# A change to a kernel

A Trainium2 kernel in Tile for eight cores. Each change is traced through the code before it is run; then its result is given, and at the end why.

## The reference

~~~python
import numpy as np
import jax
import jax.numpy as jnp
def _softmax(x, axis=-1):
    return jax.nn.softmax(x, axis=axis)
def _gelu(x):
    return jax.nn.gelu(x, approximate=True)
def _silu(x):
    return jax.nn.silu(x)
def _sigmoid(x):
    return jax.nn.sigmoid(x)
def _layernorm(x, axis=-1, eps=1e-05):
    m = jnp.mean(x, axis=axis, keepdims=True)
    v = jnp.var(x, axis=axis, keepdims=True)
    return (x - m) / jnp.sqrt(v + eps)
def _scatter_add(tgt, idx, src, axis=0):
    return tgt.at[idx].add(src)
def _segment_sum(src, seg, n):
    return jax.ops.segment_sum(src, seg, n)
kernel_name = 'mk_recurrent_d1_jaxref_r4_b4a310'
def setup_float32(seed: int=0):
    np.random.seed(seed)
    _w = jnp.asarray
    def _L0_attn_setup():
        import jax, jax.numpy as jnp
        import numpy as np
        import math
        D_MODEL = 512
        NUM_HEADS = 16
        D_K = D_MODEL // NUM_HEADS
        SEQ_LEN = 512
        THETA = 10000.0
        BATCH = 2
        def _rope(t):
            S = t.shape[-2]
            dk = t.shape[-1]
            inv_freq = jnp.exp(-math.log(THETA) * jnp.arange(0, dk, 2, dtype=jnp.float32) / dk)
            pos = jnp.arange(S, dtype=jnp.float32)
            freqs = pos[:, None] * inv_freq[None, :]
            cos = jnp.cos(freqs)
            sin = jnp.sin(freqs)
            t1 = t[..., ::2]
            t2 = t[..., 1::2]
            rot = jnp.stack([t1 * cos - t2 * sin, t1 * sin + t2 * cos], axis=-1)
            return rot.reshape(t.shape)
        key = jax.random.key(0)
        ks = jax.random.split(key, 5)
        std = (2.0 / (D_MODEL + D_MODEL)) ** 0.5
        return {'x': jax.random.normal(ks[0], (BATCH, SEQ_LEN, D_MODEL), dtype=jnp.float32), 'Wq': jax.random.normal(ks[1], (D_MODEL, D_MODEL), dtype=jnp.float32) * std, 'Wk': jax.random.normal(ks[2], (D_MODEL, D_MODEL), dtype=jnp.float32) * std, 'Wv': jax.random.normal(ks[3], (D_MODEL, D_MODEL), dtype=jnp.float32) * std, 'Wo': jax.random.normal(ks[4], (D_MODEL, D_MODEL), dtype=jnp.float32) * std}
    _L0_attn_in = _L0_attn_setup()
    def _L0_ffn_setup():
        import jax, jax.numpy as jnp
        import numpy as np
        EPS = 1e-06
        Q_B = 128.0
        def layer_norm(x):
            mean = jnp.mean(x, axis=-1, keepdims=True)
            var = jnp.var(x, axis=-1, keepdims=True)
            return (x - mean) / jnp.sqrt(var + EPS)
        def absmax_quant(x):
            gamma = jnp.max(jnp.abs(x), axis=-1, keepdims=True)
            x_hat = jnp.clip(x * Q_B / gamma, -Q_B + EPS, Q_B - EPS)
            return x_hat * gamma / Q_B
        def ternarize_weights(w):
            gamma = jnp.mean(jnp.abs(w))
            return jnp.sign(jnp.round(w / (gamma + EPS))) * gamma
        def bitlinear(x, w):
            xn = layer_norm(x)
            x_hat = xn + jax.lax.stop_gradient(absmax_quant(xn) - xn)
            w_hat = w + jax.lax.stop_gradient(ternarize_weights(w) - w)
            return jnp.einsum('bsd,od->bso', x_hat, w_hat)
        key = jax.random.key(0)
        k1, k2, k3 = jax.random.split(key, 3)
        B, S, D = (4, 512, 512)
        x = jax.random.normal(k1, (B, S, D), dtype=jnp.float32)
        w_fc = jax.random.normal(k2, (4 * D, D), dtype=jnp.float32) / np.sqrt(D)
        w_proj = jax.random.normal(k3, (D, 4 * D), dtype=jnp.float32) / np.sqrt(4 * D)
        return {'x': x, 'w_fc': w_fc, 'w_proj': w_proj}
    _L0_ffn_in = _L0_ffn_setup()
    _d = {'L0_attn_x': _L0_attn_in['x'], 'L0_attn_Wq': _L0_attn_in['Wq'], 'L0_attn_Wk': _L0_attn_in['Wk'], 'L0_attn_Wv': _L0_attn_in['Wv'], 'L0_attn_Wo': _L0_attn_in['Wo'], 'L0_ffn_w_fc': _L0_ffn_in['w_fc'], 'L0_ffn_w_proj': _L0_ffn_in['w_proj']}
    _x0 = _d['L0_attn_x']
    _d['L0_attn_x'] = jax.random.normal(jax.random.fold_in(jax.random.key(0), 1), (8, 512, 512), dtype=_x0.dtype)
    del _x0
    return _d
def reference_float32(L0_attn_x, L0_attn_Wq, L0_attn_Wk, L0_attn_Wv, L0_attn_Wo, L0_ffn_w_fc, L0_ffn_w_proj):
    def _L0_attn_ref(x, Wq, Wk, Wv, Wo):
        import jax, jax.numpy as jnp
        import numpy as np
        import math
        D_MODEL = 512
        NUM_HEADS = 16
        D_K = D_MODEL // NUM_HEADS
        SEQ_LEN = 512
        THETA = 10000.0
        BATCH = 2
        def _rope(t):
            S = t.shape[-2]
            dk = t.shape[-1]
            inv_freq = jnp.exp(-math.log(THETA) * jnp.arange(0, dk, 2, dtype=jnp.float32) / dk)
            pos = jnp.arange(S, dtype=jnp.float32)
            freqs = pos[:, None] * inv_freq[None, :]
            cos = jnp.cos(freqs)
            sin = jnp.sin(freqs)
            t1 = t[..., ::2]
            t2 = t[..., 1::2]
            rot = jnp.stack([t1 * cos - t2 * sin, t1 * sin + t2 * cos], axis=-1)
            return rot.reshape(t.shape)
        B, S, D = x.shape
        H, dk = (NUM_HEADS, D // NUM_HEADS)
        def split_heads(t):
            return t.reshape(B, S, H, dk).transpose(0, 2, 1, 3)
        q = split_heads(x @ Wq.T)
        k = split_heads(x @ Wk.T)
        v = split_heads(x @ Wv.T)
        q = _rope(q)
        k = _rope(k)
        scores = jnp.einsum('bhqd,bhkd->bhqk', q, k) / math.sqrt(dk)
        causal = jnp.tril(jnp.ones((S, S), dtype=bool))
        scores = jnp.where(causal[None, None], scores, -jnp.inf)
        attn = jax.nn.softmax(scores, axis=-1)
        ctx = jnp.einsum('bhqk,bhkd->bhqd', attn, v)
        ctx = ctx.transpose(0, 2, 1, 3).reshape(B, S, D)
        return ctx @ Wo.T
    def _L0_ffn_ref(x, w_fc, w_proj):
        import jax, jax.numpy as jnp
        import numpy as np
        EPS = 1e-06
        Q_B = 128.0
        def layer_norm(x):
            mean = jnp.mean(x, axis=-1, keepdims=True)
            var = jnp.var(x, axis=-1, keepdims=True)
            return (x - mean) / jnp.sqrt(var + EPS)
        def absmax_quant(x):
            gamma = jnp.max(jnp.abs(x), axis=-1, keepdims=True)
            x_hat = jnp.clip(x * Q_B / gamma, -Q_B + EPS, Q_B - EPS)
            return x_hat * gamma / Q_B
        def ternarize_weights(w):
            gamma = jnp.mean(jnp.abs(w))
            return jnp.sign(jnp.round(w / (gamma + EPS))) * gamma
        def bitlinear(x, w):
            xn = layer_norm(x)
            x_hat = xn + jax.lax.stop_gradient(absmax_quant(xn) - xn)
            w_hat = w + jax.lax.stop_gradient(ternarize_weights(w) - w)
            return jnp.einsum('bsd,od->bso', x_hat, w_hat)
        h = bitlinear(x, w_fc)
        h = jax.nn.gelu(h, approximate=False)
        return bitlinear(h, w_proj)
    x = L0_attn_x
    xn = _layernorm(x, axis=-1)
    s = _L0_attn_ref(xn, L0_attn_Wq, L0_attn_Wk, L0_attn_Wv, L0_attn_Wo)
    g = _silu(_L0_ffn_ref(xn, L0_ffn_w_fc, L0_ffn_w_proj))
    x = x + s * g
    return x
_drawn_inputs = setup_float32
def setup_float32(seed=0):
    import zlib
    import numpy as np
    out = dict(_drawn_inputs(seed))
    spreads = {}
    factors = {}
    for name, (base, spread) in spreads.items():
        noise = np.random.default_rng([zlib.crc32(name.encode()), seed]).standard_normal(out[name].shape)
        drawn = base * np.exp(spread * noise) if base else spread * noise
        out[name] = jnp.asarray(drawn.astype(out[name].dtype))
    for name, factor in factors.items():
        out[name] = (out[name] * factor).astype(out[name].dtype)
    return out
def setup_inputs():
    return {k: jnp.asarray(v).astype(jnp.bfloat16) for k, v in setup_float32(0).items()}
def reference(**inputs):
    out = reference_float32(**{k: v.astype(jnp.float32) for k, v in inputs.items()})
    return jax.tree.map(lambda v: v.astype(jnp.bfloat16), out)
~~~

## The kernel

This version passes the check below. Parts that the changes do not touch are left out, as marked.

~~~python
import math
import ml_dtypes
import numpy as np
from concourse import bass, mybir
from concourse.libnrt import PhysicalAddress, get_dma_mask_from_physical, logical_to_physical_core_id
BF = mybir.dt.bfloat16
F32 = mybir.dt.float32
ALU = mybir.AluOpType
ACTF = mybir.ActivationFunctionType
AX = mybir.AxisListType
CORES = ("core_a", "core_b", "hbm")
def input_shard_spec():
    return {
        "L0_attn_x": (CORES, None, None),
        "L0_attn_Wk": (("core_a", "core_b"), "hbm"),
        "L0_attn_Wv": (CORES, None),
        "L0_attn_Wo": (CORES, None),
        "L0_ffn_w_fc": (CORES, None),
        "L0_ffn_w_proj": (None, CORES),
    }
def _consts():
    p = np.arange(128)
    t = np.arange(512)
    j = (p % 32) // 2
    inv = np.exp(-math.log(10000.0) * (2.0 * j) / 32.0)
    ang = t[None, :] * inv[:, None]
    sign = np.where(p % 2 == 0, -1.0, 1.0)[:, None]
    table = np.concatenate([np.cos(ang), np.sin(ang) * sign], axis=1)
    return np.eye(128).astype(ml_dtypes.bfloat16), table.astype(ml_dtypes.bfloat16)
def kernel(tc, ins, outs):
    nc = tc.nc
    out = outs[0]
    S = 512
    ET = mybir.EngineType
# ... lines 35 to 41 left out
    with (
# ... lines 43 to 45 left out
        tc.tile_pool(name="rows", bufs=1, space=bass.MemoryType.DRAM) as rows,
# ... lines 47 to 49 left out
    ):
        ident = big.tile([128, 128], BF, name="ident")
        x_sb = big.tile([128, 4, S], BF, name="x_sb")
        wq_sb = big.tile([128, 4, 512], BF, name="wq_sb")
        wk_sb = big.tile([128, 256], BF, name="wk_sb")
        allK = big.tile([128, 8, 2, 128], BF, name="allK")
        vo_sb = big.tile([128, 512], BF, name="vo_sb")
        allVO = big.tile([128, 8, 4, 128], BF, name="allVO")
        fc_sb = big.tile([128, 2, 512], BF, name="fc_sb")
        pj_sb = big.tile([128, 4, 256], BF, name="pj_sb")
        cst = big.tile([128, 1024], BF, name="cst")
        cos = cst[:, 0:512]
        sin = cst[:, 512:1024]
        safe = big.tile([128, 8, 64], BF, name="safe")
        part_all = big.tile([128, 8, 2], F32, name="part_all")
        allF = big.tile([128, 8, 1024], BF, name="allF")
        allP = big.tile([128, 8, 1028], BF, name="allP")
        ev = [big.tile([128, 8, 512], BF, name="ev%d" % i) for i in range(3)]
        evh = [big.tile([128, 8, 256], BF, name="evh%d" % i) for i in range(2)]
        nc.scalar.preload_act_table_set("gelu_and_others")
        for tt in range(4):
            nc.sync.dma_start(out=x_sb[:, tt, :], in_=x_d[:, tt, :])
        nc.sync.dma_start(out=ident[:], in_=id_d[:, :])
        nc.sync.dma_start(out=wq_sb[:, 0:2], in_=wq_d[:, 0:2])
        nc.sync.dma_start(out=wk_sb[:], in_=ins["L0_attn_Wk"][:, :])
        nc.sync.dma_start(out=wq_sb[:, 2:4], in_=wq_d[:, 2:4])
        nc.sync.dma_start(out=fc_sb[:], in_=fc_d)
        nc.sync.dma_start(out=pj_sb[:], in_=pj_d)
        nc.sync.dma_start(out=vo_sb[0:64, :], in_=ins["L0_attn_Wv"][:, :])
        nc.sync.dma_start(out=vo_sb[64:128, :], in_=ins["L0_attn_Wo"][:, :])
        nc.sync.dma_start(out=cst[:], in_=cst_d[:, :])
        for e in evh:
            nc.vector.memset(e[:].rearrange("p r f -> p (r f)").bitcast(F32), 0.0)
        zero = big.tile([128, 128], BF, name="zero")
        nc.gpsimd.memset(zero[:], 0.0)
        mhalf = big.tile([128, 4], F32, name="mhalf")
        nc.gpsimd.memset(mhalf[:], -0.5)
        ones_f = big.tile([128, 128], F32, name="ones_f")
        nc.gpsimd.memset(ones_f[:], 1.0)
        ones_b = big.tile([128, 128], BF, name="ones_b")
        nc.gpsimd.memset(ones_b[:], 1.0)
        v_sb = big.tile([128, 4, 16, 33], BF, name="v_sb")
        nc.gpsimd.memset(v_sb[:, :, :, 32:33], 1.0)
        nc.gpsimd.memset(ev[2][:].rearrange("p r f -> p (r f)").bitcast(F32), 0.0)
        with (
            tc.collective(
                replica_groups=[list(range(8))],
                shared_outs=[part_all[:], safe[:], allK[:], allVO[:], allF[:], allP[:]] + [e[:] for e in ev + evh],
                sems=11,
            ) as cc,
            tc.manual_schedule(engines={ET.PE, ET.Activation, ET.DVE, ET.Pool}),
        ):
            sems = cc.sems
            def gather(k, dst, src):
                inc = cc.remote_dma_broadcast_einops(dst, src, remote_sem=sems[k], repeat="R p f -> S p R f")
                cc.wait_inc(sems[k], inc, acquire=[dst])
            stats = big.tile([128, 4, 6], F32, name="stats")
            mv = big.tile([128, 4, 2], F32, name="mv")
            ve2 = big.tile([128, 4], F32, name="ve2")
            rstd2 = big.tile([128, 4], F32, name="rstd2")
            ve1 = big.tile([128, 4], F32, name="ve1")
            rstd1 = big.tile([128, 4], F32, name="rstd1")
            cfac = big.tile([128, 4], F32, name="cfac")
            xf = big.tile([128, 4, S], BF, name="xf")
            xfT = big.tile([128, 4, S], BF, name="xfT")
            wTq = big.tile([128, 4, 512], BF, name="wTq")
            def ln_stats(tt):
                nc.vector.bn_stats(stats[:, tt, :], x_sb[:, tt, :])
            def ln_moments(tt):
                nc.vector.bn_aggr(mv[:, tt, :], stats[:, tt, :])
            def ln_scale(a, b):
                nc.vector.tensor_scalar(ve2[:, a:b], mv[:, a:b, 1], 1.0 + 1e-6, 1e-11, ALU.mult, ALU.add)
                nc.gpsimd.tensor_tensor(rstd2[:, a:b], ve2[:, a:b], mhalf[:, a:b], ALU.pow)
            def ln_apply(tt):
                nc.vector.tensor_scalar(xf[:, tt, :], x_sb[:, tt, :], mv[:, tt, 0:1], rstd2[:, tt : tt + 1], ALU.subtract, ALU.mult)
            def xf_transpose(tt, pt):
                for ic in range(4):
                    nc.tensor.transpose(pt[:, ic, :], xf[:, tt, ic * 128 : (ic + 1) * 128], ident[:])
            def w_transpose(src, half):
                pt = ps_mm.tile([128, 4, 256], BF, name="m%d" % half)
                for o in range(2):
                    for ic in range(4):
                        nc.tensor.transpose(pt[:, ic, o * 128 : (o + 1) * 128], src[:, half * 2 + o, ic * 128 : (ic + 1) * 128], ident[:])
                return pt
            def tok(tt):
                return slice(tt * 128, (tt + 1) * 128)
            def split(col, name):
                hi = big.tile([128, 4], BF, name=name + "_hi")
                lo = big.tile([128, 4], BF, name=name + "_lo")
                nc.vector.tensor_copy(hi[:], col[:])
                nc.vector.tensor_tensor(lo[:], col[:], hi[:], ALU.subtract)
                return hi, lo
            def row_broadcast(ps, parts):
                for k in range(4):
                    for j, part_k in enumerate(parts):
                        nc.tensor.matmul(ps[:, k * 128 : (k + 1) * 128], part_k[:, k : k + 1].to_broadcast([128, 128]), ident[:], start=j == 0, stop=j == 1)
            warm = ps_s.tile([128, 2, 512], F32, name="s")
# ... lines 147 to 166 left out
            def rope_cos(raw):
                qc = work.tile([128, 2, 512], BF, name="qc")
                for k in range(2):
                    nc.gpsimd.tensor_tensor(qc[:, k, :], raw[:, k, :], cosc[:], ALU.mult)
                return qc
            swap = [i ^ 1 for i in range(32)]
            def rope_sin(w, c0, raw, qc):
                sh = pp.tile([128, 2, 512], BF, name="pe")
                nc.vector.stream_shuffle(sh[:].rearrange("p a b -> p (a b)").bitcast(F32), raw[:].rearrange("p a b -> p (a b)").bitcast(F32), swap)
                qs = pp.tile([128, 2, 512], BF, name="pe")
                for k in range(2):
                    nc.vector.tensor_tensor(qs[:, k, :], sh[:, k, :], sinc[:], ALU.mult)
                nc.vector.tensor_tensor(qkT[:, w, c0 : c0 + 2, :], qc[:], qs[:], ALU.add)
            tot = big.tile([128, 2], F32, name="tot")
            gam = big.tile([128, 2], F32, name="gam")
            thr = big.tile([128, 2], F32, name="thr")
            nthr = big.tile([128, 2], F32, name="nthr")
            mineF = big.tile([128, 1024], BF, name="mineF")
            mineP = big.tile([128, 1028], BF, name="mineP")
            def thresholds():
                nc.vector.tensor_reduce(tot[:], part_all[:].rearrange("p r f -> p f r"), AX.X, ALU.add)
                nc.vector.tensor_scalar(nthr[:], tot[:], -0.5 / 1048576.0, -0.5e-6, ALU.mult, ALU.add)
                nc.vector.tensor_scalar(thr[:], tot[:], 0.5 / 1048576.0, 0.5e-6, ALU.mult, ALU.add)
                nc.vector.tensor_scalar(gam[:], tot[:], 1.0 / 1048576.0, None, ALU.mult)
            def ternary(t, k):
                neg = work.tile([128, 1024], BF, name="scr")
                pos = work.tile([128, 1024], BF, name="scr")
                nc.vector.tensor_scalar(neg[:], fpT[:, k, :], nthr[:, k : k + 1], None, ALU.is_lt)
                nc.vector.tensor_scalar(pos[:], fpT[:, k, :], thr[:, k : k + 1], None, ALU.is_gt)
                nc.vector.tensor_tensor(t, pos[:], neg[:], ALU.subtract)
            def values_of(tt):
                ps = ps_mm.tile([128, 512], F32, name="m%d" % (tt % 2))
                for ic in range(4):
                    nc.tensor.matmul(ps[:], xfT[:, ic, tok(tt)], allVO[:, :, ic, 0:64], start=ic == 0, stop=ic == 3)
                nc.scalar.activation(v_sb[:, tt, :, 0:32], ps[:].rearrange("p (h d) -> p h d", h=16), ACTF.Copy, scale=cfac[:, tt : tt + 1])
            def qk(w, c0, banks=None):
                ps = [b[:] for b in banks] if banks else ps_s.tile([128, 2, 512], F32, name="s")
# ... lines 204 to 209 left out
                raw = work.tile([128, 2, 512], BF, name="raw", bufs=3)
# ... lines 211 to 216 left out
            def run(gen):
                for raw in gen:
                    pass
                return raw
            qkT = big.tile([128, 2, 4, S], BF, name="qkT")
            part = big.tile([128, 2], F32, name="part")
            mineK = big.tile([128, 256], BF, name="mineK")
            mineVO = big.tile([128, 512], BF, name="mineVO")
            partm = big.tile([128, 2], F32, name="partm")
            fpT = big.tile([128, 2, 1024], BF, name="fpT")
            cosc = big.tile([128, 512], BF, name="cosc")
            sinc = big.tile([128, 512], BF, name="sinc")
            wqa = w_transpose(wq_sb, 0)
            nc.scalar.copy(wTq[:, :, 0:128], wqa[:, :, 0:128])
            kp = ps_av.tile([128, 2, 128], BF, name="av")
# ... lines 232 to 236 left out
            xp = [ps_av.tile([128, 4, 128], BF, name="av")]
            xf_transpose(0, xp[0])
            nc.scalar.copy(xfT[:, :, tok(0)], xp[0][:])
            xp.append(ps_av.tile([128, 4, 128], BF, name="av"))
            xf_transpose(1, xp[1])
            nc.scalar.copy(xfT[:, :, tok(1)], xp[1][:])
            xp.append(ps_s.tile([128, 4, 128], BF, name="s"))
            rawT = ps_s.tile([128, 2, 1024], BF, name="s")
# ... lines 245 to 249 left out
            xp.append(ps_av.tile([128, 4, 128], BF, name="av"))
# ... lines 251 to 257 left out
            vop = ps_av.tile([128, 4, 128], BF, name="av")
# ... lines 259 to 263 left out
            scr = work.tile([128, 1024], BF, name="scr")
# ... lines 265 to 269 left out
            cb = ps_av.tile([128, 512], F32, name="av")
            row_broadcast(cb, cparts)
            gp = ps_av.tile([128, 512], F32, name="av")
# ... lines 273 to 278 left out
            raw_q1 = run(qk(0, 2, [ps_mm.tile([128, 512], F32, name="m%d" % k) for k in range(2)]))
# ... lines 280 to 297 left out
            hT = big.tile([128, 16, S], BF, name="hT")
            sums = {}
            def up(r):
                ps = ps_s.tile([128, 2, 512], F32, name="s")
                for fo in range(2):
                    for ic in range(4):
                        o = ic * 256 + fo * 128
                        nc.tensor.matmul(ps[:, fo, :], allF[:, r, o : o + 128], xfT[:, ic, :], start=ic == 0, stop=ic == 3)
                h = hT[:, 2 * r : 2 * r + 2, :]
                nc.scalar.activation(h, ps[:], ACTF.Gelu, scale=gam[:, 0:1])
                sums[r] = [None, None]
                if r < 7:
                    hidden_sum(r)
                    hidden_square(r)
                    hidden_square_sum(r)
                if 1 <= r < 6:
                    for a, b in zip(sums[r - 1], sums[r]):
                        nc.vector.tensor_tensor(b[:], a[:], b[:], ALU.add)
            def hidden_sum(r):
                h1 = work.tile([128, S], BF, name="h1", bufs=3)
                nc.gpsimd.tensor_tensor(h1[:], hT[:, 2 * r, :], hT[:, 2 * r + 1, :], ALU.add)
                sums[r][0] = h1
            def hidden_square(r):
                sq = work.tile([128, 2, S], BF, name="sq")
                h = hT[:, 2 * r : 2 * r + 2, :]
                nc.vector.tensor_tensor(sq[:], h, h, ALU.mult)
                sums[r][1] = sq
            def hidden_square_sum(r):
                sq = sums[r][1]
                h2 = work.tile([128, S], BF, name="h2", bufs=3)
                nc.vector.tensor_tensor(h2[:], sq[:, 0, :], sq[:, 1, :], ALU.add)
                sums[r][1] = h2
            def hidden_stats(r, ks):
                for k in ks:
                    for tt in range(4):
                        nc.tensor.matmul(st_ps[:, k, tt : tt + 1], sums[r][k][:, tok(tt)], ones_b[:, 0:1], start=False, stop=r == 7, skip_group_check=True)
            for r in range(8):
                up(r)
                if r == 1:
                    rc = ps_mm.tile([128, 4], F32, name="m0")
                    for oc in range(4):
                        for fo in range(2):
                            o = fo * 512 + oc * 128
                            nc.tensor.matmul(rc[:, oc : oc + 1], mineP[:, o : o + 128], ones_b[:, 0:1], start=fo == 0, stop=fo == 1)
                    nc.vector.tensor_copy(mineP[:, 1024:1028], rc[:])
                    gather(2, allP[:], mineP[:])
                    st_ps = ps_av.tile([128, 2, 4], F32, name="av")
                    nc.tensor.matmul(st_ps[:].rearrange("p a b -> p (a b)"), zero[:], zero[:, 0:8], start=True, stop=False, skip_group_check=True)
                if r == 7:
                    hidden_stats(5, (0, 1))
                if r == 5:
                    rcs = big.tile([128, 4], F32, name="rcs")
                    nc.vector.tensor_reduce(rcs[:], allP[:, :, 1024:1028].rearrange("p r f -> p f r"), AX.X, ALU.add)
                    line = rows.tile([4, 128], F32, name="rcs_line")
                    rs = big.tile([128, 512], F32, name="rs")
                    nc.sync.dma_start(out=line[:, :].rearrange("k p -> p k"), in_=rcs[:])
                    nc.sync.dma_start(out=rs[:], in_=line[:, :].rearrange("k p -> (k p)").partition_broadcast(128))
            inv_sqrt = 1.0 / math.sqrt(32.0)
            order = [0, 2, 3, 1]
            groups = {0: [4], 1: [2, 2], 2: [1, 1, 1, 1], 3: [1, 1, 1, 1]}
            units = [(qt, sum(groups[qt][:k]), nh) for qt in order for k, nh in enumerate(groups[qt])]
            rec_all = big.tile([128, 64], F32, name="rec_all")
            first = [sum(nh * 4 for _, _, nh in units[:u]) for u in range(len(units))]
# ... lines 361 to 366 left out
            nm = big.tile([128, 4], F32, name="nm")
            hs = big.tile([128, 4], F32, name="hs")
            ps_of = {}
            down_ps = {}
            def scores(u):
                qt, c0, nh = units[u]
                n = qt + 1
                ps = [ps_s.tile([128, 2, 512], F32, name="s") for _ in range(2)]
# ... lines 375 to 386 left out
            def exps(u, half):
                qt, c0, nh = units[u]
                n = qt + 1
                pe = pp.tile([128, 2, nh, n, 128], BF, name="pe")
                nc.scalar.activation(
                    pe[:].rearrange("p b c k q -> p b (c k q)"), ps_of[u][half][:, :, 0 : nh * n * 128], ACTF.Exp, scale=inv_sqrt
                )
                pes[u, half] = pe
            def causal(u, half):
                qt, c0, nh = units[u]
                pe = pes[u, half]
                nc.gpsimd.affine_select(
                    pe[:, :, :, qt, :], pe[:, :, :, qt, :],
                    pattern=[[0, 2], [0, nh], [1, 128]], compare_op=ALU.is_ge, fill=0.0, base=0, channel_multiplier=-1,
                )
            def values(u, part, half):
# ... lines 403 to 405 left out
                if half == 0:
                    ctxs[u, part] = ps_av.tile([128, nc2, 4, 33], F32, name="av")
                av = ctxs[u, part]
                pe = pes[u, half]
                for j in (2 * half, 2 * half + 1):
                    for ci in range(nc2):
                        h = (c0 + part * 2 + ci) * 4 + j
                        for kc in range(n):
                            nc.tensor.matmul(av[:, ci, j, :], pe[:, j % 2, part * 2 + ci, kc, :], v_sb[:, kc, h, :], start=kc == 0, stop=kc == n - 1)
            def normalise(u, part):
                nc2 = min(units[u][2], 2)
                av = ctxs[u, part]
                ctx = work.tile([128, nc2, 4, 32], BF, name="ctx", bufs=4)
                rec = recs[u][:, part * 2 : part * 2 + nc2]
                nc.vector.reciprocal(rec, av[:, :, :, 32:33])
                nc.vector.tensor_tensor(ctx[:], av[:, :, :, 0:32], rec.to_broadcast([128, nc2, 4, 32]), ALU.mult)
                ctxs[u, part] = ctx
            def flip(u, part):
                nc2 = min(units[u][2], 2)
                ctx = ctxs.pop((u, part))
                ct = ps_av.tile([128, nc2, 128], BF, name="av")
                for ci in range(nc2):
                    nc.tensor.transpose(ct[:, ci, :], ctx[:, ci].rearrange("p a b -> p (a b)"), ident[:])
                ctxTs[u, part] = ct
            def keep(u, part):
                ct = ctxTs[u, part]
                ctxT = work.tile([128, min(units[u][2], 2), 128], BF, name="ctxT", bufs=4)
                nc.vector.tensor_copy(ctxT[:], ct[:])
                ctxTs[u, part] = ctxT
            def wo(u, part, ci):
                qt, c0, nh = units[u]
                ctxT = ctxTs[u, part]
                c = c0 + part * 2 + ci
                if c == 0:
                    pos[qt] = ps_mm.tile([128, 512], F32, name="m1")
                po = pos[qt]
                if qt == order[3] and c == 3:
                    for k in range(2):
                        nc.tensor.matmul(po[:, k * 256 : k * 256 + 256], ctxT[:, ci, :], allVO[:, k * 4 : k * 4 + 4, c, 64:128], start=False, stop=True, skip_group_check=True)
                else:
                    nc.tensor.matmul(po[:], ctxT[:, ci, :], allVO[:, :, c, 64:128], start=c == 0, stop=c == 3, skip_group_check=True)
            def down(i):
                k, c = divmod(i, 16)
                qt = order[k]
                if c == 0:
                    down_ps[k] = ps_mm.tile([128, 512], F32, name="m0")
                nc.tensor.matmul(down_ps[k][:], hT[:, c, tok(qt)], allP[:, c // 2, (c % 2) * 512 : (c % 2) * 512 + 512], start=c == 0, stop=c == 15)
            us, ths, hus = {}, {}, {}
            whole = slice(0, 512)
            def column_half(k):
                return slice(k * 256, k * 256 + 256)
            def once(table, k, dtype, name, bufs=2):
                if k not in table:
                    table[k] = work.tile([128, 512], dtype, name=name, bufs=bufs)
                return table[k]
            def drain(k, cols=whole):
                u = once(us, k, F32, "u")
                qt = order[k]
                nc.vector.scalar_tensor_tensor(u[:, cols], rs[:, cols], nm[:, qt : qt + 1], down_ps[k][:, cols], ALU.mult, ALU.add)
            def squash(k, cols=whole):
                th = once(ths, k, F32, "th")
                nc.scalar.activation(th[:, cols], us[k][:, cols], ACTF.Tanh, scale=hs[:, order[k] : order[k] + 1])
            def halve(k, cols=whole):
                hu = once(hus, k, BF, "hu")
                nc.vector.tensor_scalar(hu[:, cols], us[k][:, cols], hs[:, order[k] : order[k] + 1], None, ALU.mult)
            def gate(k, cols=whole):
                g = once(gates, order[k], BF, "g", 4)
                nc.vector.scalar_tensor_tensor(g[:, cols], ths[k][:, cols], 1.0, hus[k][:, cols], ALU.add, ALU.mult)
            sgs = {}
            def gated(k):
                qt = order[k]
                sgs[k] = work.tile([128, 512], BF, name="sg")
                nc.vector.tensor_tensor(sgs[k][:], pos[qt][:], gates[qt][:], ALU.mult)
            def residual(k):
                qt = order[k]
                sg = sgs[k]
                y = work.tile([128, 512], BF, name="y")
                nc.vector.tensor_tensor(y[:], sg[:], x_sb[:, qt, :], ALU.add)
                sgs[k] = y
            def publish(k):
                qt = order[k]
                if k == 2:
                    send([(sgs[k][:], ev[k], sems[3 + k])])
                else:
                    gather(3 + k, ev[k][:], sgs[k][:])
                nc.sync.dma_start(out=out[:, tok(qt), :].rearrange("r p d -> p r d"), in_=ev[k][:])
            yh = {}
            sgh = {}
            def finish_gate(k):
                cols = column_half(k)
                sgh[k] = work.tile([128, 256], BF, name="sgh")
                nc.vector.tensor_tensor(sgh[k][:], pos[order[3]][:, cols], gates[order[3]][:, cols], ALU.mult)
            def finish_half(k):
                yh[k] = work.tile([128, 256], BF, name="yh")
                nc.vector.tensor_tensor(yh[k][:], sgh[k][:], x_sb[:, order[3], column_half(k)], ALU.add)
            def send(pieces):
                for arm in tc.SwitchCoreId([ET.Pool], n=512):
                    node, base = arm.pa.node_id, arm.logical - arm.logical % 8
                    cores = [logical_to_physical_core_id(base + r, node, trn_type="TRN2") for r in range(8)]
                    masks = [get_dma_mask_from_physical(c, cores[0]) for c in cores]
                    to, me = PhysicalAddress.from_phys(cores[0]), arm.logical % 8
                    for src, dst, sem in pieces:
                        cc.remote_dma(dst[:, me, :], src, remote_sem=sem, pid=to.pnc, routing_id=to.rid, dma_engine_mask=masks[me])
                    if me == 0:
                        for src, dst, sem in pieces:
                            cc.wait_inc(sem, sum(bin(m).count("1") for m in masks), acquire=[dst[:]])
            good = big.tile([128, 1], mybir.dt.int32, name="good")
            same = big.tile([128, 64], BF, name="same")
            def check_sums():
                inside = big.tile([128, 64], BF, name="inside")
                nc.gpsimd.tensor_scalar(inside[:], rec_all[:], 1e-25, None, ALU.is_ge)
                nc.gpsimd.tensor_scalar(same[:], rec_all[:], 1e25, None, ALU.is_le)
                nc.gpsimd.tensor_tensor(same[:], inside[:], same[:], ALU.mult)
            def share_check():
                gather(10, safe[:], same[:])
            def total_good():
                cp = ps_s.tile([128, 2, 512], F32, name="s")
                nc.tensor.matmul(cp[:, 0, :], ones_b[:], safe[:].rearrange("p r f -> p (r f)"), start=True, stop=True)
                total = big.tile([128, 1], F32, name="total")
                junk = work.tile([128, 512], BF, name="y")
                nc.scalar.activation(junk[:], cp[:, 0, :], ACTF.Copy, accum_out=total[:])
                nc.scalar.copy(good[:], total[:])
            def send_last():
                send([(yh[0][:], evh[0], sems[6]), (yh[1][:], evh[1], sems[9])])
                for k in range(2):
                    nc.sync.dma_start(out=out[:, tok(order[3]), k * 256 : k * 256 + 256].rearrange("r p d -> p r d"), in_=evh[k][:])
            def norm_mean():
                nc.vector.tensor_scalar(nm[:], st_ps[:, 0, :], -1.0 / 2048.0, None, ALU.mult)
            hv = big.tile([128, 4], F32, name="hv")
            def norm_scale():
                hq = big.tile([128, 4], F32, name="hq")
                nc.vector.tensor_scalar(hv[:], st_ps[:, 1, :], 1.0 / 2048.0, None, ALU.mult)
                nc.vector.tensor_tensor(hq[:], nm[:], nm[:], ALU.mult)
                nc.vector.tensor_tensor(hv[:], hv[:], hq[:], ALU.subtract)
                nc.vector.tensor_scalar(hv[:], hv[:], 0.0, 1e-6, ALU.max, ALU.add)
            def norm_pow():
                nc.gpsimd.tensor_tensor(hs[:], hv[:], mhalf[:], ALU.pow)
            def norm_gain():
                nc.vector.tensor_scalar(hs[:], hs[:], gam[:, 1:2], 0.5, ALU.mult, ALU.mult)
            plan = """
            D0 HC GEL D1 D2 ST6 D3 TBL D4 SQ HA S0 D5 HB D6 EB0 D7 ST7b ST7a D8 NS D9 EA0 D10 MB0 D11 D12 D13 S1 MA0 D14 EB1 D15 U0
            HSP EA1 VA0.1 VA0.0 VB0.0 VB0.1 X0.0 D16 MB1 S2 X0.1 MA1 D17 EA2 D18 HS D19 H0 F0.0 EB2 VA1.0 MA2 VB1.0 C0.0 D20 X1.0
            D21 T0 MB2 S3 W0.0.0 EA3 G0 W0.0.1 F0.1 VA2.0 D22 C0.1 EB3 MA3 VB2.0 W0.1.0 X2.0 W0.1.1 MB3 S4 SG0 F1.0 VA3.0 EA4 VB3.0
            D23 C1.0 Y0 D24 EB4 X3.0 W1.0.0 MA4 F2.0 D25 P0 C2.0 D26 MB4 S5 W2.0.0 EA5 D27 VA4.0 VB4.0 D28 X4.0 EB5 D29 MA5 D30 D31
            F4.0 VA5.0 U1 MB5 S6 VB5.0 C4.0 EA6 H1 D32 F3.0 D33 X5.0 D34 C3.0 EB6 D35 MA6 W3.0.0 W4.0.0 F5.0 T1 VA6.0 MB6 C5.0 S7
            D36 G1 EA7 VB6.0 D37 X6.0 D38 D39 EB7 SG1 D40 MA7 F6.0 D41 C6.0 VA7.0 Y1 W5.0.0 MB7 S8 P1 W6.0.0 EA8 VB7.0 D42 X7.0 D43
            D44 EB8 D45 MA8 F7.0 D46 C7.0 VA8.0 D47 MB8 S9 U2 W7.0.0 EB9 VB8.0 H2 D48 D49 X8.0 EA9 D50 MB9 D51 F8.0 D52 C8.0 D53 T2
            MA9 S10 D54 G2 EA10 W8.0.0 VA9.0 D55 SG2 VB9.0 EB10 D56 MA10 X9.0 D57 D58 D59 Y2 MB10 D60 D61 P2 VA10.0 VB10.0 F9.0 D62
            X10.0 D63 C9.0 F10.0 KA U3a W9.0.0 C10.0 W9.0.1 T3a H3a W10.0.0 U3b KP W10.0.1 G3a T3b H3b SG3a G3b Y3a SG3b Y3b
            """.split()
            def do(token):
                if token in fixed:
                    fixed[token]()
                    return
                name = token.rstrip("0123456789.")
                args = [int(a) for a in token[len(name) :].split(".")]
                steps[name](*args)
            fixed = {
                "GEL": lambda: None,
                "HC": lambda: None,
                "U3a": lambda: drain(3, column_half(0)),
                "U3b": lambda: drain(3, column_half(1)),
                "T3a": lambda: squash(3, column_half(0)),
                "T3b": lambda: squash(3, column_half(1)),
                "H3a": lambda: halve(3, column_half(0)),
                "H3b": lambda: halve(3, column_half(1)),
                "G3a": lambda: gate(3, column_half(0)),
                "G3b": lambda: gate(3, column_half(1)),
                "SG3a": lambda: finish_gate(0),
                "SG3b": lambda: finish_gate(1),
                "Y3a": lambda: finish_half(0),
                "Y3b": lambda: finish_half(1),
                "TBL": lambda: nc.scalar.preload_act_table_set("exp_and_others"),
                "HA": lambda: hidden_sum(7),
                "SQ": lambda: hidden_square(7),
                "HB": lambda: hidden_square_sum(7),
                "ST6": lambda: hidden_stats(6, (0, 1)),
                "ST7a": lambda: hidden_stats(7, (0,)),
                "ST7b": lambda: hidden_stats(7, (1,)),
                "NS": lambda: (norm_mean(), norm_scale()),
                "HSP": norm_pow,
                "HS": norm_gain,
                "KA": check_sums,
                "KP": share_check,
            }
            steps = {
                "S": scores,
                "EA": lambda u: exps(u, 0),
                "EB": lambda u: exps(u, 1),
                "MA": lambda u: causal(u, 0),
# ... lines 596 to 616 left out
        with tc.If(n_good < 65536):
            ys = [hT[:, qt, :] for qt in range(4)]
            def slow_tile(qt):
                n = qt + 1
                po = ps_mm.tile([128, 512], F32, name="m1")
                for c in range(4):
                    ctx = work.tile([128, 1, 4, 32], BF, name="ctx", bufs=4)
                    for j in range(4):
                        rows = slice(j * 32, j * 32 + 32)
                        ps = ps_s.tile([128, 2, 512], F32, name="s")
                        nc.tensor.matmul(ps[:, 0, 0 : n * 128], qkT[rows, 0, c, tok(qt)], qkT[rows, 1, c, 0 : n * 128], start=True, stop=True)
                        sc = work.tile([128, 512], F32, name="u")
                        nc.scalar.copy(sc[:, 0 : n * 128], ps[:, 0, 0 : n * 128])
                        nc.gpsimd.affine_select(
                            sc[:, tok(qt)], sc[:, tok(qt)],
                            pattern=[[-1, 128]], compare_op=ALU.is_ge, fill=-3e38, base=0, channel_multiplier=1,
                        )
                        top = work.tile([128, 2], F32, name="top")
                        nc.vector.tensor_reduce(top[:, 0:1], sc[:, 0 : n * 128], AX.X, ALU.max)
                        nc.vector.tensor_scalar(top[:, 1:2], top[:, 0:1], -inv_sqrt, None, ALU.mult)
                        pe = pp.tile([128, 4, 128], BF, name="pe")
                        nc.scalar.activation(
                            pe[:, 0:n, :].rearrange("p a b -> p (a b)"), sc[:, 0 : n * 128], ACTF.Exp, scale=inv_sqrt, bias=top[:, 1:2]
                        )
                        tp = ps_av.tile([128, 4, 128], BF, name="av")
                        for kc in range(n):
                            nc.tensor.transpose(tp[:, kc, :], pe[:, kc, :], ident[:])
                        pT = pp.tile([128, 4, 128], BF, name="pe")
                        nc.vector.tensor_copy(pT[:, 0:n, :], tp[:, 0:n, :])
                        av = ps_av.tile([128, 33], F32, name="av")
                        for kc in range(n):
                            nc.tensor.matmul(av[:], pT[:, kc, :], v_sb[:, kc, c * 4 + j, :], start=kc == 0, stop=kc == n - 1)
                        inv = work.tile([128, 1], F32, name="inv")
                        nc.vector.reciprocal(inv[:], av[:, 32:33])
                        nc.vector.tensor_scalar(ctx[:, 0, j, :], av[:, 0:32], inv[:, 0:1], None, ALU.mult)
                    ct = ps_av.tile([128, 128], BF, name="av")
                    nc.tensor.transpose(ct[:], ctx[:, 0].rearrange("p a b -> p (a b)"), ident[:])
                    ctxT = work.tile([128, 1, 128], BF, name="ctxT", bufs=4)
                    nc.vector.tensor_copy(ctxT[:, 0, :], ct[:])
                    nc.tensor.matmul(po[:], ctxT[:, 0, :], allVO[:, :, c, 64:128], start=c == 0, stop=c == 3)
                sg = work.tile([128, 512], BF, name="sg")
                nc.vector.tensor_tensor(sg[:], po[:], gates[qt][:], ALU.mult)
                nc.vector.tensor_tensor(ys[qt], sg[:], x_sb[:, qt, :], ALU.add)
            for qt in range(4):
                slow_tile(qt)
            all_ys = [e[:] for e in ev] + [allF[:, :, 0:512]]
            with tc.collective(replica_groups=[list(range(8))], shared_outs=all_ys, sems=4) as cc:
                for qt in range(4):
                    inc = cc.remote_dma_broadcast_einops(all_ys[qt], ys[qt], remote_sem=cc.sems[qt], repeat="R p f -> S p R f")
                    cc.wait_inc(cc.sems[qt], inc, acquire=[all_ys[qt]])
                    nc.sync.dma_start(out=out[:, tok(qt), :].rearrange("r p d -> p r d"), in_=all_ys[qt])
~~~

## The check

Each version is built for the chip and then run in the instruction-level simulator with its race detector on. The run must end, and the outputs must be finite and agree with the reference within bounds. A version can fail by a data race, a semaphore race, a deadlock, NaN or inf, wrong values, a read of memory that it has not written, or a refusal by the build. The simulator fills memory that was never written with NaN and refuses most reads of bytes that still belong to an earlier tile. Tile gives a tile its slot at its first write; tiles of one tag take their slots in the order in which the code first writes them, while other ready work may be reordered; a deadlock over slots is found when the kernel is built.

## Change 1, to the kernel above

~~~diff
--- before.py
+++ after.py
@@ -64,8 +64,9 @@
         part_all = big.tile([128, 8, 2], F32, name="part_all")
         allF = big.tile([128, 8, 1024], BF, name="allF")
         allP = big.tile([128, 8, 1028], BF, name="allP")
-        ev = [big.tile([128, 8, 512], BF, name="ev%d" % i) for i in range(3)]
-        evh = [big.tile([128, 8, 256], BF, name="evh%d" % i) for i in range(2)]
+        ev = [big.tile([128, 8, 512], BF, name="ev%d" % i) for i in range(2)]
+        evn = [big.tile([128, 4, 512], BF, name="evn%d" % i) for i in range(2)]
+        evh = [big.tile([128, 4, 256], BF, name="evh%d" % i) for i in range(4)]
         nc.scalar.preload_act_table_set("gelu_and_others")
         for tt in range(4):
             nc.sync.dma_start(out=x_sb[:, tt, :], in_=x_d[:, tt, :])
@@ -90,12 +91,13 @@
         nc.gpsimd.memset(ones_b[:], 1.0)
         v_sb = big.tile([128, 4, 16, 33], BF, name="v_sb")
         nc.gpsimd.memset(v_sb[:, :, :, 32:33], 1.0)
-        nc.gpsimd.memset(ev[2][:].rearrange("p r f -> p (r f)").bitcast(F32), 0.0)
+        for e in evn:
+            nc.gpsimd.memset(e[:].rearrange("p r f -> p (r f)").bitcast(F32), 0.0)
         with (
             tc.collective(
                 replica_groups=[list(range(8))],
-                shared_outs=[part_all[:], safe[:], allK[:], allVO[:], allF[:], allP[:]] + [e[:] for e in ev + evh],
-                sems=11,
+                shared_outs=[part_all[:], safe[:], allK[:], allVO[:], allF[:], allP[:]] + [e[:] for e in ev + evn + evh],
+                sems=14,
             ) as cc,
             tc.manual_schedule(engines={ET.PE, ET.Activation, ET.DVE, ET.Pool}),
         ):
@@ -333,7 +335,7 @@
                         nc.tensor.matmul(st_ps[:, k, tt : tt + 1], sums[r][k][:, tok(tt)], ones_b[:, 0:1], start=False, stop=r == 7, skip_group_check=True)
             for r in range(8):
                 up(r)
-                if r == 1:
+                if r == 2:
                     rc = ps_mm.tile([128, 4], F32, name="m0")
                     for oc in range(4):
                         for fo in range(2):
@@ -427,10 +429,13 @@
                 for ci in range(nc2):
                     nc.tensor.transpose(ct[:, ci, :], ctx[:, ci].rearrange("p a b -> p (a b)"), ident[:])
                 ctxTs[u, part] = ct
-            def keep(u, part):
+            def keep(u, part, engine="V"):
                 ct = ctxTs[u, part]
                 ctxT = work.tile([128, min(units[u][2], 2), 128], BF, name="ctxT", bufs=4)
-                nc.vector.tensor_copy(ctxT[:], ct[:])
+                if engine == "A":
+                    nc.scalar.copy(ctxT[:], ct[:])
+                else:
+                    nc.vector.tensor_copy(ctxT[:], ct[:])
                 ctxTs[u, part] = ctxT
             def wo(u, part, ci):
                 qt, c0, nh = units[u]
@@ -465,8 +470,11 @@
             def squash(k, cols=whole):
                 th = once(ths, k, F32, "th")
                 nc.scalar.activation(th[:, cols], us[k][:, cols], ACTF.Tanh, scale=hs[:, order[k] : order[k] + 1])
-            def halve(k, cols=whole):
+            def halve(k, engine="V", cols=whole):
                 hu = once(hus, k, BF, "hu")
+                if engine == "A":
+                    nc.scalar.activation(hu[:, cols], us[k][:, cols], ACTF.Copy, scale=hs[:, order[k] : order[k] + 1])
+                    return
                 nc.vector.tensor_scalar(hu[:, cols], us[k][:, cols], hs[:, order[k] : order[k] + 1], None, ALU.mult)
             def gate(k, cols=whole):
                 g = once(gates, order[k], BF, "g", 4)
@@ -476,18 +484,20 @@
                 qt = order[k]
                 sgs[k] = work.tile([128, 512], BF, name="sg")
                 nc.vector.tensor_tensor(sgs[k][:], pos[qt][:], gates[qt][:], ALU.mult)
-            def residual(k):
+            def residual(k, engine="V"):
                 qt = order[k]
                 sg = sgs[k]
                 y = work.tile([128, 512], BF, name="y")
-                nc.vector.tensor_tensor(y[:], sg[:], x_sb[:, qt, :], ALU.add)
+                (nc.gpsimd if engine == "P" else nc.vector).tensor_tensor(y[:], sg[:], x_sb[:, qt, :], ALU.add)
                 sgs[k] = y
             def publish(k):
                 qt = order[k]
                 if k == 2:
-                    send([(sgs[k][:], ev[k], sems[3 + k])])
-                else:
-                    gather(3 + k, ev[k][:], sgs[k][:])
+                    send([(sgs[k][:], [(evn[0], sems[5]), (evn[1], sems[6])])])
+                    for h in range(2):
+                        nc.sync.dma_start(out=out[4 * h : 4 * h + 4, tok(qt), :].rearrange("r p d -> p r d"), in_=evn[h][:])
+                    return
+                gather(3 + k, ev[k][:], sgs[k][:])
                 nc.sync.dma_start(out=out[:, tok(qt), :].rearrange("r p d -> p r d"), in_=ev[k][:])
             yh = {}
             sgh = {}
@@ -504,11 +514,13 @@
                     cores = [logical_to_physical_core_id(base + r, node, trn_type="TRN2") for r in range(8)]
                     masks = [get_dma_mask_from_physical(c, cores[0]) for c in cores]
                     to, me = PhysicalAddress.from_phys(cores[0]), arm.logical % 8
-                    for src, dst, sem in pieces:
-                        cc.remote_dma(dst[:, me, :], src, remote_sem=sem, pid=to.pnc, routing_id=to.rid, dma_engine_mask=masks[me])
+                    for src, targets in pieces:
+                        dst, sem = targets[me // 4]
+                        cc.remote_dma(dst[:, me % 4, :], src, remote_sem=sem, pid=to.pnc, routing_id=to.rid, dma_engine_mask=masks[me])
                     if me == 0:
-                        for src, dst, sem in pieces:
-                            cc.wait_inc(sem, sum(bin(m).count("1") for m in masks), acquire=[dst[:]])
+                        for src, targets in pieces:
+                            for k, (dst, sem) in enumerate(targets):
+                                cc.wait_inc(sem, sum(bin(m).count("1") for m in masks[k * 4 : k * 4 + 4]), acquire=[dst[:]])
             good = big.tile([128, 1], mybir.dt.int32, name="good")
             same = big.tile([128, 64], BF, name="same")
             def check_sums():
@@ -517,7 +529,7 @@
                 nc.gpsimd.tensor_scalar(same[:], rec_all[:], 1e25, None, ALU.is_le)
                 nc.gpsimd.tensor_tensor(same[:], inside[:], same[:], ALU.mult)
             def share_check():
-                gather(10, safe[:], same[:])
+                gather(13, safe[:], same[:])
             def total_good():
                 cp = ps_s.tile([128, 2, 512], F32, name="s")
                 nc.tensor.matmul(cp[:, 0, :], ones_b[:], safe[:].rearrange("p r f -> p (r f)"), start=True, stop=True)
@@ -526,9 +538,10 @@
                 nc.scalar.activation(junk[:], cp[:, 0, :], ACTF.Copy, accum_out=total[:])
                 nc.scalar.copy(good[:], total[:])
             def send_last():
-                send([(yh[0][:], evh[0], sems[6]), (yh[1][:], evh[1], sems[9])])
+                send([(yh[k][:], [(evh[2 * k + h], sems[9 + 2 * k + h]) for h in range(2)]) for k in range(2)])
                 for k in range(2):
-                    nc.sync.dma_start(out=out[:, tok(order[3]), k * 256 : k * 256 + 256].rearrange("r p d -> p r d"), in_=evh[k][:])
+                    for h in range(2):
+                        nc.sync.dma_start(out=out[4 * h : 4 * h + 4, tok(order[3]), k * 256 : k * 256 + 256].rearrange("r p d -> p r d"), in_=evh[2 * k + h][:])
             def norm_mean():
                 nc.vector.tensor_scalar(nm[:], st_ps[:, 0, :], -1.0 / 2048.0, None, ALU.mult)
             hv = big.tile([128, 4], F32, name="hv")
@@ -543,23 +556,26 @@
             def norm_gain():
                 nc.vector.tensor_scalar(hs[:], hs[:], gam[:, 1:2], 0.5, ALU.mult, ALU.mult)
             plan = """
-            D0 HC GEL D1 D2 ST6 D3 TBL D4 SQ HA S0 D5 HB D6 EB0 D7 ST7b ST7a D8 NS D9 EA0 D10 MB0 D11 D12 D13 S1 MA0 D14 EB1 D15 U0
-            HSP EA1 VA0.1 VA0.0 VB0.0 VB0.1 X0.0 D16 MB1 S2 X0.1 MA1 D17 EA2 D18 HS D19 H0 F0.0 EB2 VA1.0 MA2 VB1.0 C0.0 D20 X1.0
-            D21 T0 MB2 S3 W0.0.0 EA3 G0 W0.0.1 F0.1 VA2.0 D22 C0.1 EB3 MA3 VB2.0 W0.1.0 X2.0 W0.1.1 MB3 S4 SG0 F1.0 VA3.0 EA4 VB3.0
-            D23 C1.0 Y0 D24 EB4 X3.0 W1.0.0 MA4 F2.0 D25 P0 C2.0 D26 MB4 S5 W2.0.0 EA5 D27 VA4.0 VB4.0 D28 X4.0 EB5 D29 MA5 D30 D31
-            F4.0 VA5.0 U1 MB5 S6 VB5.0 C4.0 EA6 H1 D32 F3.0 D33 X5.0 D34 C3.0 EB6 D35 MA6 W3.0.0 W4.0.0 F5.0 T1 VA6.0 MB6 C5.0 S7
-            D36 G1 EA7 VB6.0 D37 X6.0 D38 D39 EB7 SG1 D40 MA7 F6.0 D41 C6.0 VA7.0 Y1 W5.0.0 MB7 S8 P1 W6.0.0 EA8 VB7.0 D42 X7.0 D43
-            D44 EB8 D45 MA8 F7.0 D46 C7.0 VA8.0 D47 MB8 S9 U2 W7.0.0 EB9 VB8.0 H2 D48 D49 X8.0 EA9 D50 MB9 D51 F8.0 D52 C8.0 D53 T2
-            MA9 S10 D54 G2 EA10 W8.0.0 VA9.0 D55 SG2 VB9.0 EB10 D56 MA10 X9.0 D57 D58 D59 Y2 MB10 D60 D61 P2 VA10.0 VB10.0 F9.0 D62
-            X10.0 D63 C9.0 F10.0 KA U3a W9.0.0 C10.0 W9.0.1 T3a H3a W10.0.0 U3b KP W10.0.1 G3a T3b H3b SG3a G3b Y3a SG3b Y3b
+            D0 HC GEL D1 D2 ST6 D3 TBL D4 SQ HA S0 D5 HB D6 EA0 D7 ST7b ST7a D8 NS D9 EB0 D10 MA0 D11 D12 D13 S1 MB0 D14 EA1 D15
+            VA0.0 VA0.1 U0 HSP EB1 VB0.0 VB0.1 X0.0 D16 MB1 S2 X0.1 MA1 F0.0 D17 EA2 C0.0 D18 HS F0.1 W0.0.0 H0 EB2 W0.0.1 MA2 C0.1
+            VA1.0 VB1.0 T0 W0.1.0 MB2 X1.0 S3 W0.1.1 G0 EB3 F1.0 VA2.0 VB2.0 D19 SG0 EA3 D20 MB3 D21 X2.0 D22 C1.0@A D23 MA3 Y0 S4
+            W1.0.0 P0 EA4 F2.0 VA3.0 VB3.0 C2.0 D24 X3.0 EB4 D25 MA4 W2.0.0 D26 F3.0 MB4 S5 C3.0 VA4.0 W3.0.0 EA5 VB4.0 D27 X4.0 D28
+            EB5 D29 MA5 D30 D31 F4.0 VA5.0 U1 C4.0@A MB5 S6 W4.0.0 EA6 H1 VB5.0 D32 X5.0 D33 D34 EB6 D35 MA6 F5.0 D36 C5.0 VA6.0 T1
+            D37 MB6 S7 VB6.0 G1 EA7 D38 D39 X6.0 D40 D41 SG1 EB7 F6.0 MA7 D42 D43 Y1 W5.0.0 C6.0@A VA7.0 MB7 S8 P1 VB7.0 EA8 W6.0.0
+            X7.0 D44 D45 D46 EB8 F7.0 MA8 D47 C7.0 U2 VA8.0 W7.0.0 MB8 S9 H2 T2 D48 VB8.0 D49 EA9 X8.0 D50 D51 G2 D52 EB9 F8.0 MA9
+            D53 C8.0 D54 D55 W8.0.0 MB9 S10 SG2 VA9.0 EA10 D56 Y2 D57 D58 P2 VB9.0 EB10 D59 MA10 X9.0 D60 D61 D62 MB10 D63 F9.0
+            VA10.0 U3a C9.0@A VB10.0 U3b H3a@A W9.0.0 X10.0 W9.0.1 T3a H3b@A G3a F10.0 KA T3b C10.0 G3b W10.0.0 W10.0.1 KP SG3a Y3a
+            SG3b Y3b
             """.split()
             def do(token):
+                token, _, engine = token.partition("@")
+                extra = [engine] if engine else []
                 if token in fixed:
-                    fixed[token]()
+                    fixed[token](*extra)
                     return
                 name = token.rstrip("0123456789.")
                 args = [int(a) for a in token[len(name) :].split(".")]
-                steps[name](*args)
+                steps[name](*args, *extra)
             fixed = {
                 "GEL": lambda: None,
                 "HC": lambda: None,
@@ -567,8 +583,8 @@
                 "U3b": lambda: drain(3, column_half(1)),
                 "T3a": lambda: squash(3, column_half(0)),
                 "T3b": lambda: squash(3, column_half(1)),
-                "H3a": lambda: halve(3, column_half(0)),
-                "H3b": lambda: halve(3, column_half(1)),
+                "H3a": lambda e="V": halve(3, e, column_half(0)),
+                "H3b": lambda e="V": halve(3, e, column_half(1)),
                 "G3a": lambda: gate(3, column_half(0)),
                 "G3b": lambda: gate(3, column_half(1)),
                 "SG3a": lambda: finish_gate(0),
@@ -659,7 +675,7 @@
                 nc.vector.tensor_tensor(ys[qt], sg[:], x_sb[:, qt, :], ALU.add)
             for qt in range(4):
                 slow_tile(qt)
-            all_ys = [e[:] for e in ev] + [allF[:, :, 0:512]]
+            all_ys = [e[:] for e in ev] + [allF[:, :, k * 512 : k * 512 + 512] for k in range(2)]
             with tc.collective(replica_groups=[list(range(8))], shared_outs=all_ys, sems=4) as cc:
                 for qt in range(4):
                     inc = cc.remote_dma_broadcast_einops(all_ys[qt], ys[qt], remote_sem=cc.sems[qt], repeat="R p f -> S p R f")
~~~

### Trace

1. The hunks in order.
- Buffers: `ev` 3 to 2 tiles; new `evn`, two `[128, 4, 512]`; `evh` becomes four `[128, 4, 256]`.
- The Pool memset covers both `evn`; `shared_outs` gains `evn`; `sems` 11 to 14.
- The `rc`/`gather(2)`/`st_ps` block moves from `r == 1` to `r == 2` (tags m0 and av, semaphore 2).
- `keep` and `halve` gain a ScalarE form, `residual` a Pool form.
- `publish(2)`, `send` and `send_last` split senders by `me // 4`; semaphores 5, 6 and 9 to 12. `share_check` uses 13.
- New `plan`; `do` parses `@`; `H3a`/`H3b` pass an engine.
- Slow path: `all_ys` takes two halves of `allF`.

2. Space. Before: 3 × 8192 + 2 × 4096 = 32768 bytes per partition. After: 2 × 8192 + 2 × 4096 + 4 × 2048 = 32768. Nothing grows.

3. Who writes the new buffers first? Only core 0 receives these sends, yet every core stores them to `out`. `for e in evh: nc.vector.memset(...)` still runs over all four `evh`, and `for e in evn: nc.gpsimd.memset` covers both `evn`. 4 × 512 BF16 elements read as 1024 F32, so the bitcast is whole. `ev[0]` and `ev[1]` are filled by `gather(3)` and `gather(4)`, which broadcast to all eight rows. No unwritten byte is stored.

4. Semaphores. Printed uses before: 2, 3, 4, 5, 6, 9, 10. The remaining gathers into `part_all`, `allK`, `allVO`, `allF` sit in unprinted lines; those are four, and 0, 1, 7, 8 are the four indices left of eleven. Now: 3 and 4 for P0 and P1, 5 and 6 for `evn`, `9 + 2 * k + h` gives 9, 10, 11, 12, and 13 for the check. Index 6 lost its old owner `evh[0]` in the same diff. Each is used once; 13 is inside `sems=14`.

5. Does each wait match its increments? Sender `me = 0`: `targets[0]`, row 0. `me = 3`: `targets[0]`, row 3. `me = 4`: `targets[1]`, row 0. `me = 7`: `targets[1]`, row 3. Core 0 waits on target 0 for the popcounts of `masks[0:4]` and on target 1 for `masks[4:8]`, exactly those senders. The wait is the full total, so no partial set of arrivals can satisfy it; the Trainium skill's DMA page says only the full count means all data landed. Both waits acquire their own `dst[:]`, and the stores follow. Rows: `out[4 * h : 4 * h + 4]` from `[h]` puts sender 4h + i in row 4h + i. Shapes `[128, 512]` and `[128, 256]` match their sources.

6. Move to `r == 2`. Is `st_ps` used before that? `hidden_stats(5, ...)` is at `r == 7`, ST6 and ST7 in the plan. `allP` is first read by the reduce at `r == 5`, later than the gather. `rc` in m0 is copied out by VectorE before D0 takes m0. `sums` accumulates for `1 <= r < 6` regardless. The move only delays.

7. New operands. `nc.scalar.copy(ctxT[:], ct[:])` reads PSUM and writes SBUF BF16, legal for ScalarE. `ACTF.Copy` with `scale=hs[:, ...]` has the form of `values_of` with `cfac`. Copy is a filler in every table set, so the active exp set serves it. `residual` with "P" would touch only SBUF, and no Y token carries `@P`.

8. Token parsing. `C1.0@A` gives token `C1.0`, name `C`, args [1, 0], extra ["A"]. The `C` entry of `steps` is in lines left out; `keep`'s new signature accepts the call. `H3a@A` calls its lambda with "A", hence `halve(3, "A", column_half(0))`. Plain `H1` calls `halve(1)`. Only H3a and H3b among fixed names carry an engine.

9. Slots of av. The pool's buffer count is unprinted; two is tested, being the tightest count that holds both parts of unit 0. `st_ps` ends at NS. VA0.0 and VA0.1 take the slots; X0.0 precedes F0.0, X0.1 precedes F0.1. VA1.0 needs the F0.0 tile: C0.0 is earlier. F1.0 needs C0.1: earlier. VA2.0 needs X1.0: earlier. Middle: F2.0 needs C1.0@A, before it; VA3.0 needs X2.0; F3.0 needs C2.0; VA4.0 needs X3.0; F4.0 needs C3.0; VA5.0 needs X4.0; F5.0 needs C4.0@A; VA6.0 needs X5.0; F6.0 needs C5.0; VA7.0 needs X6.0; F7.0 needs C6.0@A; VA8.0 needs X7.0; F8.0 needs C7.0; VA9.0 needs X8.0. Last: F9.0 needs C8.0, VA10.0 needs X9.0, F10.0 needs C9.0@A. All stand earlier, so no cycle forms at two slots.

10. Banks m0 and m1. D16 needs U0, D32 needs U1, D48 needs U2: each U stands after D15, D31, D47 and before its successor. U3a and U3b follow D63. D0 to D63 each appear once, in order. For m1: W1.0.0 follows SG0, W5.0.0 follows SG1, W9.0.0 follows SG2. SG0 follows W0.1.1, SG1 follows W4.0.0, SG2 follows W8.0.0, SG3a follows W10.0.1. Each W follows its C, for example C0.1 before W0.1.0 and C10.0 before W10.0.0.

11. Tags s and pe. Could a scores step find its slot held? S1 follows EA0 and EB0; S4 follows EB3 then EA3; S7 follows EA6, EB6; S10 follows EA9, EB9. For pe: the old plan held EB0, EA0, EB1, EA1 before VA0, four tiles. The new plan peaks at EB2 with EA1, EB1, EA2, EB2, also four; EB3 comes after VA1.0 and VB1.0 free two. EA10 has only EB9 beside it. No demand above the old one.

12. Data order. Every M stands between its E and V: MA0, MB0 before VA0.0; MB3, MA3 before VA3.0; MA5 before VA5.0 and MB5 before VB5.0; MB10 before VB10.0. Every VA precedes its VB, which matters because `half == 0` allocates. VA9.0 follows S10 and MA9. HSP precedes HS, HS precedes H0 and T0. T2 and H2 precede G2; T3a, H3a precede G3a; T3b, H3b precede G3b. U3b precedes H3b@A. X10.0 precedes KA, so `rec_all` is complete; KP follows KA.

13. Other ring tags. `u`, `th`, `hu` with two buffers: index 3 reuses index 1, whose readers end at G1. `ctxT` with four: C3.0 reuses C0.0's slot, last read by W0.0.1, earlier. `ctx`: X3.0 reuses X0.0's, read by F0.0, earlier.

14. PSUM groups. VA and VB of one tile write disjoint `j` columns, and each `kc` chain starts and stops without interleaving in that bank, so a later clear of bits touches only the bits of finished sums, not their data. The chains `W1..W4`, `W5..W8` keep c = 0 to 3.

15. Slow path. `all_ys` still has four entries: `ev[0]`, `ev[1]`, and `allF` columns 0:512 and 512:1024, disjoint in every row. `up` was the last reader of `allF`. How the builder treats two strided slices of one tile in `shared_outs` is unprinted; the bytes do not overlap.

16. Weighing. No printed line yields a fault. The riskiest new access is core 0's store of `evn[1]` and of the odd `evh`, closed by the waits on `masks[k * 4 : k * 4 + 4]` with `acquire=[dst[:]]`. What remains is the unseen `steps` entry for C and the double `allF` slice. The forecast is a pass.

Verdict before the run: it passes the check (chance of passing: 87 in 100).

### Result

The version passed the check.

## Why change 1 passed

A near version gave wrong values:

~~~text
AssertionError: relative error 8.650151e-01 > 2e-2
assert 0.8650151312922991 < 0.02
~~~

From that version to this one:

~~~diff
--- before.py
+++ after.py
@@ -542,5 +542,5 @@
                 for k in range(2):
                     for h in range(2):
-                        nc.sync.dma_start(out=out[4 * h : 4 * h + 4, tok(3), k * 256 : k * 256 + 256].rearrange("r p d -> p r d"), in_=evh[2 * k + h][:])
+                        nc.sync.dma_start(out=out[4 * h : 4 * h + 4, tok(order[3]), k * 256 : k * 256 + 256].rearrange("r p d -> p r d"), in_=evh[2 * k + h][:])
             def norm_mean():
                 nc.vector.tensor_scalar(nm[:], st_ps[:, 0, :], -1.0 / 2048.0, None, ALU.mult)
~~~

The rule comes from the code: `order = [0, 2, 3, 1]`, so step index and token block differ, and the last step (k = 3) holds block `order[3]` = 1. `finish_gate` and `finish_half` read `pos[order[3]]`, `gates[order[3]]` and `x_sb[:, order[3], ...]`. The rewritten stores in `send_last` must name the same block, and they do: `out[4 * h : 4 * h + 4, tok(order[3]), ...]`. `tok(1)` is tokens 128 to 255 on the middle axis of `out`.

The near version wrote `tok(3)`, tokens 384 to 511, at this place. Those belong to k = 2, since `order[2]` is 3 and `publish(2)` stores `evn[h]` with `tok(qt)`. Block 3 is then stored twice with different data and block 1 not at all on the fast path. Shapes, semaphores and rows are the same, so only values can tell.

The message fits. If block 1 reads as zero (relative error 1) and block 3 ends with block 1's data (about the square root of 2 for unrelated rows of equal size), the total is sqrt((1 + 2) / 4) = 0.866, against the printed 0.865. That the block reads as zero is inferred; the message does not name the place.

On a chip. No chip run of this version is shown, and a pass in the simulator leaves that open.

The trace in hindsight. The forecast was right. Step 5 decided most: it closed the row split `4 * h` and the popcount totals, but of the stores to `out` it checked only rows, never the token slice. `tok(order[3])`, which the near run shows to be decisive, is not tested in any step, so the pass was reached with that gap. Step 4 rested on left-out lines for indices 0, 1, 7 and 8, step 8 for the `C` entry, and step 9 on an assumed two buffers. The pass settles the `C` entry and the two `allF` slices in `shared_outs` for build. The values of the slow path remain not run.

To carry over. When stores of a reordered tile loop are rewritten or split, check each destination slice through the order table (here `order[3]` is 1, not 3), beside the row index and the semaphore totals.
